# A change to a kernel

A Trainium2 kernel in raw Bass for eight cores. Each change is traced through the code before it is run; then its result is given, and at the end why.

## The inputs

From the reference program:

~~~python
kernel_name = 'mk_prb_d1_jaxref_2048_062567'
def setup_inputs(seed: int = 0):
    np.random.seed(seed)
    _w = jnp.asarray
    def _L0_attn_setup():
        import jax, jax.numpy as jnp
        import numpy as np
        N_HEAD = 16
        RMS_EPS = 1.1920929e-07
        def _rotate_half(u):
            u1 = u[..., ::2]
            u2 = u[..., 1::2]
            return jnp.stack((-u2, u1), axis=-1).reshape(u.shape)
        def _rope_sin_cos(T, D):
            inv_freq = 1.0 / 10000.0 ** (jnp.arange(0, D, 2, dtype=jnp.float32) / D)
            t = jnp.arange(T, dtype=jnp.float32)
            freqs = t[:, None] * inv_freq[None, :]
            sin = jnp.repeat(jnp.sin(freqs), 2, axis=-1)
            cos = jnp.repeat(jnp.cos(freqs), 2, axis=-1)
            return (sin[None, None], cos[None, None])
        def _rms_norm(u):
            return u * jax.lax.rsqrt(jnp.mean(u * u, axis=-1, keepdims=True) + RMS_EPS)
        key = jax.random.key(seed)
        k1, k2, k3 = jax.random.split(key, 3)
        B, T, C = (2, 2048, 2048)
        x = jax.random.normal(k1, (B, T, C), dtype=jnp.float32)
        W_qkv = jax.random.normal(k2, (3 * C, C), dtype=jnp.float32) * 0.02
        W_o = jax.random.normal(k3, (C, C), dtype=jnp.float32) * 0.02
        return {'x': x, 'W_qkv': W_qkv, 'W_o': W_o}
    _L0_attn_in = _L0_attn_setup()
    def _L0_ffn_setup():
        import jax, jax.numpy as jnp
        import numpy as np
        NUM_EXPERTS = 32
        TOP_K = 4
        HIDDEN = 2048
        INTER = 768
        key = jax.random.key(seed)
        k1, k2, k3, k4 = jax.random.split(key, 4)
        hidden_states = jax.random.normal(k1, (4, 512, HIDDEN), dtype=jnp.float32)
        gate = jax.random.normal(k2, (HIDDEN, NUM_EXPERTS), dtype=jnp.float32) * 0.02
        gate_up_proj = jax.random.normal(k3, (NUM_EXPERTS, HIDDEN, 2 * INTER), dtype=jnp.float32) * 0.02
        down_proj = jax.random.normal(k4, (NUM_EXPERTS, INTER, HIDDEN), dtype=jnp.float32) * 0.02
        return {'hidden_states': hidden_states, 'gate': gate, 'gate_up_proj': gate_up_proj, 'down_proj': down_proj}
    _L0_ffn_in = _L0_ffn_setup()
    _d = {
        "L0_attn_x": _L0_attn_in["x"],
        "L0_attn_W_qkv": _L0_attn_in["W_qkv"],
        "L0_attn_W_o": _L0_attn_in["W_o"],
        "L0_ffn_gate": _L0_ffn_in["gate"],
        "L0_ffn_gate_up_proj": _L0_ffn_in["gate_up_proj"],
        "L0_ffn_down_proj": _L0_ffn_in["down_proj"],
    }
    _x0 = _d["L0_attn_x"]
    _d["L0_attn_x"] = jax.random.normal(jax.random.fold_in(jax.random.key(seed), 1), (4, 2048, 2048), dtype=_x0.dtype)
    del _x0
    return _d
~~~

## The kernel

This version passes the check below. Parts that the changes do not touch are left out, as marked.

~~~python
import numpy as np
import ml_dtypes
import concourse.bass as bass
import concourse.mybir as mybir
from concourse.bass_utils import run_bass_kernel_spmd
F32 = mybir.dt.float32
BF16 = mybir.dt.bfloat16
U32 = mybir.dt.uint32
I32 = mybir.dt.int32
AF = mybir.ActivationFunctionType
ALU = mybir.AluOpType
AX = mybir.AxisListType
P = 128
D = 2048
H = 16
HD = 128
TOWN = 1024
TSEQ = 2048
NE = 32
FI = 768
KD = D // P
KF = FI // P
NT = TOWN // P
NTS = TSEQ // P
NB = 2 * NE
NPC = 6
PW = 6144
# ... lines 28 to 34 stand in the diff
SB_TOP = 229344
def attention_steps():
# ... lines 37 to 47 left out
def expert_steps():
    out = [("TX", 0, 0)]
    for e in range(NE):
# ... lines 51 to 58 left out
                ("HT", m, 0), piece_step(m, 4), piece_step(x, 2)]
        if e + 1 < NE:
# ... lines 61 to 67 stand in the diff
    every = [i for i, st in enumerate(exp) if st[0] != "TX"]
    slots, ends = every[:-SPARE], every[-NT:]
    out, pos = list(att[:LEAD]), LEAD
# ... lines 71 to 81 left out
SCHED = schedule()
ENTS = [(g, half * NT + i, max(0, (i - 4 * g) * P), i >= 4 * g)
        for g in range(2) for i in range(4 * g + 4) for half in range(2)]
ENTS = [en for g in range(2) for en in ENTS if en[0] == g]
# ... lines 86 to 93 left out
        for half in range(2):
            m["LN", i, half] = (nm % 4, nm // 4)
            nm += 1
    for kind, u, v in SCHED:
# ... lines 98 to 120 left out
MU, AU, AF_COUNT = bank_uses()
GU_ORDER = [(u, v) for kind, u, v in SCHED if kind == "GU"]
def build_nc():
    nc = bass.Bass("TRN2", target_bir_lowering=False)
    x_d = nc.dram_tensor("x_tiles", [NTS, P, D], F32, kind="ExternalInput")
    watt_d = nc.dram_tensor("watt", [64, P, 2048], F32, kind="ExternalInput")
# ... lines 127 to 141 stand in the diff
        esz = {BF16: 2, F32: 4, U32: 4, I32: 4}[dtype]
        nbytes = int(np.prod(shape[1:])) * esz
        assert SB_BASE + off + nbytes <= SB_TOP, (name, off, nbytes)
        return nc.alloc_sbuf_tensor_at(name, shape, dtype, offset=SB_BASE + off)
    xnT = at("xnT", [P, KD * TSEQ], BF16, 0)
    resid = at("resid", [P, NT * D], F32, 0)
    RING = 65536
    ring = [at(f"ring{i}", [P, PW], BF16, RING + i * 12288) for i in range(NR)]
    WR = RING + NR * 12288
    wring = [at(f"wring{i}", [P, 2048], BF16, WR + i * 4096) for i in range(NW)]
    AT = WR + NW * 4096
    vbuf = at("vbuf", [P, NTS * 256], BF16, AT)
# ... lines 154 to 161 left out
    rope = at("rope_sb", [P, 2 * TSEQ], BF16, AT + 25600)
# ... lines 163 to 165 left out
    M0 = C0 + 2048
    xT = [at(f"xT{i}", [P, D], BF16, M0 + i * 4096) for i in range(2)]
    yb = [at(f"yb{i}", [P, D // 2], F32, M0 + 8192 + i * 4096) for i in range(2)]
    xg = at("xg", [P, D], BF16, M0 + 16384)
    hb = [at(f"hb{i}", [P, FI], BF16, M0 + 20480 + i * 1536) for i in range(2)]
    hT = at("hT", [P, FI], BF16, M0 + 23552)
    gs = [at(f"gs{i}", [P, 192], F32, M0 + 25088 + i * 768) for i in range(2)]
    sl = [at(f"sl{i}", [P, 192], F32, M0 + 26624 + i * 768) for i in range(2)]
# ... lines 174 to 182 stand in the diff
    identb = at("identb", [P, P], BF16, C1)
    permb = at("permb", [P, P], BF16, C1 + 256)
# ... lines 185 to 196 stand in the diff
    r_eq = at("r_eq", [P, 256], F32, RT + 1024)
    r_c = at("r_c", [P, 256], F32, RT + 2048)
    r_oh = [at(f"r_oh{j}", [P, 256], F32, RT + 3072 + 1024 * j) for j in range(4)]
# ... lines 200 to 211 left out
    r_xe = at("r_xe", [P, 32], F32, RT + 9856)
    r_v = at("r_v", [P, 256], F32, RT + 9984)
    r_v4 = at("r_v4", [P, 32], F32, RT + 11008)
# ... lines 215 to 220 stand in the diff
    PA = [ES.enter_context(nc.psum_tensor(f"PA{i}", [P, 512], F32)) for i in range(4)]
    PMb = [t[:].bitcast(BF16) for t in PM]
    sem = lambda n: ES.enter_context(nc.semaphore(n))
    m_full = [sem(f"m_full{i}") for i in range(4)]
    m_free = [sem(f"m_free{i}") for i in range(4)]
    a_full = [sem(f"a_full{i}") for i in range(4)]
    a_free = [sem(f"a_free{i}") for i in range(4)]
    c_const = sem("c_const")
    c_rope = sem("c_rope")
    c_id = sem("c_id")
    c_fc = sem("c_fc")
# ... lines 232 to 238 stand in the diff
    rt_ex = sem("rt_ex")
    rt_m = sem("rt_m")
# ... lines 241 to 249 stand in the diff
    sum_dve = sem("sum_dve")
    sq_act = sem("sq_act")
# ... lines 252 to 269 left out
    def xcols(k, c0, n):
        return xnT[:, k * TSEQ + c0: k * TSEQ + c0 + n]
    def x_half(half, i):
        return xnT[:].rearrange("p (k t) -> p k t", t=TSEQ)[:, 8 * half:8 * half + 8, i * P:(i + 1) * P]
# ... lines 274 to 280 stand in the diff
        if kind == "W":
            return 48 + 4 * u + v
# ... lines 283 to 291 left out
    def m_read(engine, *key):
        bank, n = MU[key]
        engine.wait_ge(m_free[bank], n + 1)
    def a_filled(engine, *key):
        engine.wait_ge(a_full[AU[key][0]], AF_COUNT[key])
    def a_read(engine, *key):
        bank, n = AU[key]
        engine.wait_ge(a_free[bank], n + 1)
    def pe_ln(tensor, i):
        tensor.wait_ge(ln_out, i + 1)
        for half in range(2):
            bank, n = MU["LN", i, half]
            if n:
# ... lines 305 to 330 stand in the diff
        if tt == 0:
            for w in (w0, w0 + 1):
                tensor.wait_ge(w_in[w % NW], w_count(w))
        if n:
            tensor.wait_ge(a_free[bank], n)
        for s in range(2):
            for k in range(KD):
                mm = tensor.matmul(out=PA[bank][:, s * 256:(s + 1) * 256],
                                   lhsT=xcols(k, (2 * tt + s) * P, P),
                                   rhs=wring[(w0 + k // 8) % NW][:, (k % 8) * 256:(k % 8 + 1) * 256],
                                   start=(k == 0), stop=(k == KD - 1))
        mm.then_inc(a_full[bank], 1)
# ... lines 343 to 346 left out
    def pe_ssq(tensor, h, t):
        bank, n = AU["SS", h, t]
        if n:
            tensor.wait_ge(a_free[bank], n)
# ... lines 351 to 361 left out
        bank, n = AU["Q", h, t]
# ... lines 363 to 370 left out
        g, kt, c0, masked = ENTS[t]
# ... lines 372 to 403 left out
        bank, n = AU["W", og, tb]
# ... lines 405 to 415 left out
        for half in range(2):
# ... lines 417 to 430 left out
    def pe_gu(tensor, b, i):
# ... lines 432 to 435 left out
        bank, n = MU["GU", b, i]
        tensor.wait_ge(m_free[bank], n)
        for k in range(KD):
            mm = tensor.matmul(out=PM[bank][:, 0:384], lhsT=xT[b % 2][:, k * P:(k + 1) * P],
                               rhs=buf[:, k * 384:(k + 1) * 384], start=(k == 0), stop=(k == KD - 1))
        mm.then_inc(m_full[bank], 1)
    def pe_ht(tensor, b):
        for i in range(4):
            m_read(tensor, "GU", b, i)
        bank, n = MU["HT", b, 0]
        tensor.wait_ge(m_free[bank], n)
# ... lines 447 to 449 left out
        tr.then_inc(m_full[bank], 1)
    def pe_dn(tensor, b, i):
# ... lines 452 to 454 left out
        for c in range(2):
            bank, n = MU["DN", b, 2 * i + c]
            tensor.wait_ge(m_free[bank], n)
            for j in range(KF):
                mm = tensor.matmul(out=PM[bank][:], lhsT=hT[:, j * P:(j + 1) * P],
                                   rhs=buf[:, j * 1024 + c * 512: j * 1024 + (c + 1) * 512],
                                   start=(j == 0), stop=(j == KF - 1))
# ... lines 462 to 479 stand in the diff
                pe_q(tensor, u, v)
            elif kind == "QP":
# ... lines 482 to 503 left out
    def act_rstd(scalar, h, t):
        bank, n = AU["SS", h, t]
        a_filled(scalar, "SS", h, t)
        scalar.activation(out=rbln[:], in_=PA[bank][:], func=AF.Ln,
                          bias=fconst[:, 1:2], scale=1.0 / HD).then_inc(a_free[bank], 1)
# ... lines 509 to 520 left out
        bank, n = AU["Q", h, t]
        a_filled(scalar, "Q", h, t)
        scalar.copy(out=q_sb[t % 2][:], in_=PA[bank][:]).then_inc(qk_ev, 1)
    def act_s(scalar, h, c):
        if 2 * c == GEND[0] + 1:
            act_sf(scalar, h, 0)
        for t in (2 * c, 2 * c + 1):
            g, kt, c0, masked = ENTS[t]
# ... lines 529 to 532 left out
            scalar.activation(out=attnT[t % 4][:, c0:512], in_=PA[bank][:, c0:512],
                              func=AF.Exp).then_inc(a_free[bank], 1)
    def act_sf(scalar, h, g):
        bank, n = AU["DE", h, g]
        scalar.wait_ge(av_pe, NEN * h + GEND[g] + 1)
        scalar.drain()
        scalar.activation(out=rbln[:], in_=PA[bank][:], func=AF.Ln).then_inc(a_free[bank], 1)
# ... lines 540 to 542 left out
        scalar.activation(out=rstd[:], in_=rbln[:], func=AF.Exp, scale=-1.0).then_inc(den_rb, 1)
    def act_gu(scalar, b, i, q):
# ... lines 545 to 552 left out
        scalar.activation(out=s[:], in_=s[:], func=AF.Exp, scale=-1.0).then_inc(silu_act, 1)
    def act_dn(scalar, b, i):
        bank, n = MU["DN", b, 2 * i]
# ... lines 556 to 563 stand in the diff
        scalar.dma_start(out=permb[:], in_=constb_d[1]).then_inc(c_const, 16)
# ... lines 565 to 610 stand in the diff
                act_q(scalar, u, v)
# ... lines 612 to 620 left out
            elif kind == "TX":
                bank, n = MU["TX", u, 1]
                scalar.wait_ge(m_full[bank], n + 1)
                scalar.copy(out=xT[u % 2][:, 8 * P:16 * P], in_=PMb[bank]).then_inc(m_free[bank], 1)
# ... lines 625 to 629 left out
        for s in range(2 * NT):
            half, tb = s // NT, s % NT
# ... lines 632 to 637 left out
    def v3(t, n=32):
        return t[:].rearrange("p (a b) -> p a b", b=n)
    def inner(ap, shape):
        return ap.unsqueeze(2).to_broadcast(shape)
    def outer(ap, shape):
        return ap.unsqueeze(1).to_broadcast(shape)
    def route_top4(vector):
        s832 = [P, 8, 32]
        iota = rtc[:, 0:32]
# ... lines 647 to 675 left out
        for tb in range(NT):
            vector.drain()
            add = vector.tensor_tensor(out=r_mc[:, (tb + 1) * 32:(tb + 2) * 32], in0=r_mc[:, tb * 32:(tb + 1) * 32],
                                       in1=r_m[:, tb * 32:(tb + 1) * 32], op=ALU.add)
        add.then_inc(rt_m, 1)
        vector.tensor_reduce(out=r_s[:], in_=m4, axis=AX.X, op=ALU.add)
# ... lines 682 to 688 stand in the diff
        s832 = [P, 8, 32]
# ... lines 690 to 770 left out
        vector.tensor_scalar(out=r_i[3][:], in0=r_i[1][:], scalar1=127, scalar2=None, op0=ALU.bitwise_and)
        vector.drain()
# ... lines 773 to 799 stand in the diff
        vector.drain()
        vector.tensor_tensor(out=qa[t % 2][:], in0=q_sb[t % 2][:], in1=rope[:, tg * 512:(tg + 1) * 512],
                             op=ALU.mult)
    def dve_rot(vector, h, t):
        tg = t if t < 2 else t - 2
        bank, n = AU["Q", h, t]
        vector.wait_ge(perm_pe, 6 * h + t + 1)
        vector.tensor_tensor(out=qb[:], in0=PA[bank][:], in1=rope[:, TSEQ + tg * 512:TSEQ + (tg + 1) * 512],
                             op=ALU.mult).then_inc(a_free[bank], 1)
        vector.drain()
        vector.tensor_add(out=qa[t % 2][:], in0=qa[t % 2][:], in1=qb[:]).then_inc(sum_dve, 1)
    def dve_norm(vector, h, t):
        dst, c0 = (qf, t * 512) if t < 2 else (kf, (t - 2) * 512)
        vector.wait_ge(ss_rstd, 6 * h + t + 1)
        vector.drain()
        vector.tensor_tensor(out=dst[:, c0:c0 + 512], in0=qa[t % 2][:], in1=rstd[:],
                             op=ALU.mult).then_inc(qk_out, 1)
# ... lines 817 to 822 left out
    def dve_s(vector, h, c):
        for t in (2 * c, 2 * c + 1):
            g, kt, c0, masked = ENTS[t]
            if masked:
                half = kt // NT
                bank, n = AU["SC", h, t]
                vector.wait_ge(a_free[bank], n + 1)
                vector.tensor_mul(out=attnT[t % 4][:, c0:c0 + P], in0=attnT[t % 4][:, c0:c0 + P],
                                  in1=maskm[:, half * P:(half + 1) * P]).then_inc(mk_dve, 1)
    def dve_sf(vector, h, g):
        bank, n = AU["AV", h, g]
# ... lines 834 to 836 left out
        vector.tensor_tensor(out=atst[g][:], in0=PA[bank][:], in1=rstd[:],
                             op=ALU.mult).then_inc(a_free[bank], 1)
    def dve_gate(vector, b, i, q):
        bank, n = MU["GU", b, i]
        vector.wait_ge(m_full[bank], n + 1)
        vector.tensor_scalar(out=gs[q % 2][:], in0=PM[bank][:, 0:192], scalar1=-80.0, scalar2=None,
                             op0=ALU.max).then_inc(gs_dve, 1)
    def dve_hidden(vector, b, i, q):
        bank, n = MU["GU", b, i]
# ... lines 846 to 849 left out
        vector.tensor_tensor(out=hb[b % 2][:, i * 192:(i + 1) * 192], in0=gs[q % 2][:],
                             in1=PM[bank][:, 192:384], op=ALU.mult).then_inc(m_free[bank], 1)
    def dve_dn(vector, b, i):
        bank, n = MU["DN", b, 2 * i + 1]
# ... lines 854 to 862 stand in the diff
        vector.drain()
        cols = slice(tb * D + og * 512, tb * D + og * 512 + 512)
        vector.tensor_tensor(out=resid[:, cols], in0=resid[:, cols], in1=PA[bank][:],
                             op=ALU.add).then_inc(a_free[bank], 1)
    def dve_sum(vector, s):
        half, tb = s // NT, s % NT
        vector.wait_ge(y4_in[s % 3], 16 * (s // 3 + 1))
# ... lines 870 to 888 stand in the diff
                elif late[0] == "QS":
                    dve_norm(vector, late[1], 5)
                else:
# ... lines 892 to 897 stand in the diff
                dve_norm(vector, u, 4)
# ... lines 899 to 915 left out
            elif kind == "TX":
                bank, n = MU["TX", u, 0]
                vector.wait_ge(m_full[bank], n + 1)
                vector.tensor_copy(out=xT[u % 2][:, 0:8 * P], in_=PMb[bank]).then_inc(m_free[bank], 1)
# ... lines 920 to 923 left out
            elif kind == "HT":
                bank, n = MU["HT", u, 0]
                vector.wait_ge(m_full[bank], n + 1)
                vector.tensor_copy(out=hT[:], in_=PMb[bank][:, 0:FI]).then_inc(m_free[bank], 1)
            elif kind == "DN":
                dve_dn(vector, u, v)
    bound = {}
    def load_piece(gpsimd, n):
        e, i = n // NPC, n % NPC
        if e == NE - 1 and i >= 4:
            gpsimd.indirect_dma_start(
                out=ring[n % NR][:], out_offset=None, in_=wall_d[:],
                in_offset=bass.IndirectOffsetOnAxis(ap=widx[:, i * 33 + NE:i * 33 + NE + 1], axis=0),
                bounds_check=bound[NE * NPC * P], oob_is_err=False).then_inc(r_in[n % NR], 16)
        else:
            gpsimd.dma_start(out=ring[n % NR][:],
                             in_=wall_d[n * P:(n + 1) * P, :]).then_inc(r_in[n % NR], 16)
    def load_other(gpsimd, n):
        e, i = n // NPC, n % NPC
        gpsimd.indirect_dma_start(
            out=ring[n % NR][:], out_offset=None, in_=wall_d[:],
            in_offset=bass.IndirectOffsetOnAxis(ap=widx[:, i * 33 + e:i * 33 + e + 1], axis=0),
            bounds_check=bound[NE * NPC * P], oob_is_err=False).then_inc(rx_in[n % NR], 16)
    def load_w(gpsimd, w):
        gpsimd.dma_start(out=wring[w % NW][:], in_=watt_d[w]).then_inc(w_in[w % NW], 16)
# ... lines 949 to 961 stand in the diff
        buf, landed, count = wo_buffer(j)
        gpsimd.dma_start(out=buf[:], in_=watt_d[48 + j]).then_inc(landed, 16)
    def w_ended(kind, u, v):
        if kind == "V" and v == NTS // 2 - 1:
            return [w_piece("V", u, 0), w_piece("V", u, 1)]
        if kind == "Q" and v in (1, 5):
# ... lines 968 to 1004 stand in the diff
            if kind in ("V", "Q", "W"):
# ... lines 1006 to 1014 left out
            elif kind == "TX":
                bank, n = MU["TX", u, 1]
                if u + 1 < NB:
                    gpsimd.wait_ge(m_full[bank], n + 1)
                    gather_x(gpsimd, u + 1)
            elif kind in ("GU", "DN"):
                piece = NPC * (u // 2) + (v if kind == "GU" else 4 + v)
                bank, n = MU[("GU", u, v) if kind == "GU" else ("DN", u, 2 * v + 1)]
                gpsimd.wait_ge(m_full[bank], n + 1)
# ... lines 1024 to 1033 left out
            scatter_y(gpsimd, late[0], late[1])
    def run_sync(sync):
# ... lines 1036 to 1046 stand in the diff
                sync.dma_start(out=ao_d[h][:, g * 512:(g + 1) * 512], in_=atst[g][:]).then_inc(at_st[g], 16)
        sync.dma_start(out=resid[:].rearrange("p (tb d) -> p tb d", d=D),
                       in_=x_d[:].rearrange("tb p d -> p tb d")[:, 0:NT, :]).then_inc(res_in, 16)
# ... lines 1050 to 1053 left out
        bank, n = MU["DN", NB - 1, 3]
        sync.wait_ge(m_full[bank], n + 1)
        sync.wait_ge(y_sc[0], 16 * NB)
        for s in range(2 * NT):
            half, tb = s // NT, s % NT
            if s == 2:
                sync.wait_ge(y_sc[1], 16 * NB)
# ... lines 1061 to 1075 left out
def _host_tables():
# ... lines 1077 to 1079 left out
    rope, masks = {}, {}
    for par in (0, 1):
        blocks = [2 * b + par for b in range(NT)] + [2 * b + 1 - par for b in range(NT)]
        pos = np.concatenate([np.arange(B * P, (B + 1) * P) for B in blocks]).astype(np.float64)
        fr = invr[:, None] * pos[None, :]
        rope[par] = np.stack([np.cos(fr), np.sin(fr)]).astype(ml_dtypes.bfloat16)
        masks[par] = np.stack([tri, np.full((P, P), float(par), dtype=np.float32)]).astype(ml_dtypes.bfloat16)
# ... lines 1087 to 1090 left out
    constb = np.stack([np.eye(P, dtype=np.float32), perm, np.ones((P, P), dtype=np.float32),
                       (np.arange(P)[:, None] < np.arange(P)[None, :]).astype(np.float32)]).astype(ml_dtypes.bfloat16)
    fconst = np.tile(np.array([[LN_EPS, RMS_EPS, -0.5 * np.log(HD), 0.0, 1.0, 0.0, 0.0, 0.0]],
                              dtype=np.float32), (P, 1))
# ... lines 1095 to 1098 left out
    return np.ascontiguousarray(np.concatenate([w, d], axis=1)).reshape(NE * NPC * P, PW)
# ... lines 1100 to 1112 left out
def _route_tables():
    rtc = np.zeros((P, 64), dtype=np.float32)
# ... lines 1115 to 1127 stand in the diff
    watt = _attention_pieces(np.asarray(L0_attn_W_qkv, dtype=np.float32), np.asarray(L0_attn_W_o, dtype=np.float32))
# ... lines 1129 to 1135 stand in the diff
        s, par = c // 2, c % 2
# ... lines 1137 to 1144 stand in the diff
    in_maps = make_in_maps(L0_attn_x, L0_attn_W_qkv, L0_attn_W_o, L0_ffn_gate,
                           L0_ffn_gate_up_proj, L0_ffn_down_proj)
# ... lines 1147 to 1149 left out
    for c in range(8):
        s, par = c // 2, c % 2
# ... lines 1152 to 1155 left out
~~~

## The check

Each version is built for the chip and then run in the instruction-level simulator with its race detector on. The run must end, and the outputs must be finite and agree with the reference within bounds. A version can fail by a data race, a semaphore race, a deadlock, NaN or inf, wrong values, a read of memory that it has not written, or a refusal by the build. The simulator fills memory that was never written with NaN and refuses most reads of bytes that still belong to an earlier tile. The race detector takes semaphore waits and drains, with what follows from them, as order. Queue order serves between TensorE's matmuls and transposes, except in the row-tile case below; on another engine it does not order a compute instruction's write after an earlier compute instruction's read, whatever the distance. It also counts as data races, when nothing orders them, two engines on one PSUM bank and 32-partition quadrant, reads included; two matmuls from different row tiles of one tiling mode into one bank and quadrant; and two Pool instructions in which different Q7 cores both read or both write the same 16 partitions, the cores being counted from each operand's start partition. A wait on an engine's compute instruction covers its earlier compute instructions. Most reads of SBUF or PSUM bytes last written under another tensor's name are refused, padding included.

## Change 1, to the kernel above

~~~diff
--- before.py
+++ after.py
@@ -28,7 +28,10 @@
 NR = 5
 NW = 4
 NX = 7
+XBUF = [0, 1, 2, 3, 4, 5, 6, 0, 1, 2, 4, 5, 6, 0, 1, 2]
+NTMP = 7
 FAR = 1 << 20
+FAR_TOK = 1 << 18
 LN_EPS = 1e-5
 RMS_EPS = 1.1920929e-07
 SB_BASE = 16512
@@ -61,7 +64,7 @@
             out.append(("TX", m + 2, 0))
         out += [piece_step(m, 5), piece_step(x, 3)]
     return out + [("HT", NB - 1, 0), piece_step(NB - 1, 4), piece_step(NB - 1, 5)]
-LEAD = 16
+LEAD = 4
 SPARE = 22
 def schedule():
     att, exp, wo = attention_steps(), expert_steps(), output_steps()
@@ -127,15 +130,13 @@
     gate_d = nc.dram_tensor("gate", [D, 32], F32, kind="ExternalInput")
     wall_d = nc.dram_tensor("wall", [NE * NPC * P, PW], F32, kind="ExternalInput")
     rtc_d = nc.dram_tensor("rtc", [P, 64], F32, kind="ExternalInput")
-    tokc_d = nc.dram_tensor("tokc", [P, 128], U32, kind="ExternalInput")
-    tab0_d = nc.dram_tensor("tab0", [P * NB, 4], U32, kind="ExternalInput")
+    routec_d = nc.dram_tensor("routec", [P, 192], BF16, kind="ExternalInput")
     rope_d = nc.dram_tensor("rope", [2, P, TSEQ], BF16, kind="ExternalInput")
     mask_d = nc.dram_tensor("maskm", [2, P, P], BF16, kind="ExternalInput")
     constb_d = nc.dram_tensor("constb", [4, P, P], BF16, kind="ExternalInput")
     fconst_d = nc.dram_tensor("fconst", [P, 8], F32, kind="ExternalInput")
     ao_d = nc.dram_tensor("ao_scr", [H, P, TOWN], BF16)
     xn_d = nc.dram_tensor("xn_scr", [TOWN, D], BF16)
-    tab_d = nc.dram_tensor("tab_scr", [P * NB, 4], U32)
     y4_d = [nc.dram_tensor(f"y4_scr{i}", [4 * TOWN, D // 2], F32) for i in range(2)]
     out_d = nc.dram_tensor("out", [NT, P, D], F32, kind="ExternalOutput")
     def at(name, shape, dtype, off):
@@ -174,9 +175,9 @@
     y4b = [at(f"y4b{i}", [P, 2 * D], F32, off) for i, off in enumerate((RING, RING + 16384, M0))]
     wend = [at(f"wend{i}", [P, 2048], BF16, RING + 32768 + i * 4096) for i in range(7)]
     xstage = [at(f"xstage{i}", [P, D], F32, off) for i, off in enumerate(
-        (M0, M0 + 8192, AT, AT + 25600, RING + 36864, RING + 45056, RING + 53248))]
+        (M0 + 8192, M0, AT + 25600, AT, RING + 36864, RING + 45056, RING + 53248))]
     xn_tmp = [at(f"xn_tmp{i}", [P, D], BF16, off) for i, off in enumerate(
-        (M0 + 16384, M0 + 20480, WR + 8192, WR + 12288))]
+        (M0 + 16384, M0 + 20480, WR + 8192, WR + 12288, RING + 24576, RING + 28672, RING + 32768))]
     lnst = [at(f"lnst{i}", [P, 24], F32, C0 + i * 96) for i in range(2)]
     lnrow = [at(f"lnrow{i}", [P, 8], F32, C0 + 256 + i * 32) for i in range(4)]
     C1 = M0 + 28160
@@ -185,12 +186,12 @@
     onesb2d = at("onesb2d", [P, P], BF16, C1 + 512)
     trib = at("trib", [P, P], BF16, C1 + 768)
     maskm = at("maskm_sb", [P, 2 * P], BF16, C1 + 1024)
-    tabS = at("tabS", [P, 4 * NB], U32, C1 + 1536)
+    tabS = at("tabS", [P, 2 * NB], U32, C1 + 1536)
     widx = at("widx", [P, 6 * 33], U32, C1 + 2560)
     rtc = at("rtc_sb", [P, 64], F32, C1 + 3360)
     fconst = at("fconst_sb", [P, 8], F32, C1 + 3680)
-    pay = at("pay", [P, 128], U32, C1 + 3712)
-    rowi = at("rowi", [P, 32], U32, C1 + 4224)
+    routec = at("routec_sb", [P, 192], BF16, C1 + 3712)
+    w4 = at("w4", [P, 32], F32, C1 + 4096)
     gateb = at("gateb", [P, KD * 32], BF16, C1 + 4352)
     RT = AT + 8192
     r_w = at("r_w", [P, 256], F32, RT)
@@ -215,6 +216,11 @@
     r_i = [at(f"r_i{i}", [P, 32], I32, RT + 11136 + 128 * i) for i in range(4)]
     r_f = [at(f"r_f{i}", [P, 32], F32, RT + 11648 + 128 * i) for i in range(4)]
     r_big = at("r_big", [P, 1024], F32, RT + 12288)
+    t_pl = [at(f"t_pl{i}", [P, 1024], BF16, off) for i, off in enumerate((RT, RT + 12288))]
+    t_bl = [at(f"t_bl{i}", [P, 512], BF16, off) for i, off in enumerate((RT + 2048, RT + 14336))]
+    t_val = [at(f"t_val{i}", [P, 1024], BF16, off) for i, off in enumerate((RT + 3072, RT + 15360))]
+    t_i = [at(f"t_i{i}", [P, NB], I32, RT + 5120 + 256 * i) for i in range(2)]
+    t_f = [at(f"t_f{i}", [P, NB], F32, RT + 5632 + 256 * i) for i in range(3)]
     from contextlib import ExitStack
     ES = ExitStack()
     PM = [ES.enter_context(nc.psum_tensor(f"PM{i}", [P, 512], F32)) for i in range(4)]
@@ -232,7 +238,7 @@
     x_in = [sem(f"x_in{i}") for i in range(NX)]
     ln_mean = sem("ln_mean")
     ln_out = sem("ln_out")
-    xs_st = [sem(f"xs_st{i}") for i in range(4)]
+    xs_st = [sem(f"xs_st{i}") for i in range(NTMP)]
     gate_in = sem("gate_in")
     rt_pe = sem("rt_pe")
     rt_sub = sem("rt_sub")
@@ -241,9 +247,8 @@
     rk_pe = sem("rk_pe")
     rt_tab = sem("rt_tab")
     rt_in = sem("rt_in")
-    tab_pre = sem("tab_pre")
-    tab_sc = sem("tab_sc")
-    tab_in = sem("tab_in")
+    tab_dve = sem("tab_dve")
+    tab_pe = sem("tab_pe")
     w_in = [sem(f"w_in{i}") for i in range(NW)]
     qk_ev = sem("qk_ev")
     perm_pe = sem("perm_pe")
@@ -274,7 +279,18 @@
     def half_in(bank):
         return PMb[bank].rearrange("p (k t) -> p k t", t=P)
     def ln_evac_act(i, half):
-        return i >= NT or (half == 1 and i % 2 == 1)
+        return i >= NT or half == 1
+    ACT_STATS = (10, 12, 13, 14, 15)
+    def ln_mean_count(i):
+        return sum(1 for j in range(i + 1) if j not in ACT_STATS)
+    def tmp_of(i):
+        return i if i < NTMP else 1 + (i - NTMP) % 3
+    def before(of, i):
+        return max((j for j in range(i) if of(j) == of(i)), default=None)
+    def x_count(i):
+        return 16 * sum(1 for j in range(i + 1) if XBUF[j] == XBUF[i])
+    def xs_count(i):
+        return 16 * sum(1 for j in range(min(i + 1, NT)) if tmp_of(j) == tmp_of(i))
     def w_piece(kind, u, v):
         if kind == "V":
             return 6 * u + v
@@ -305,26 +321,35 @@
                 tensor.wait_ge(m_free[bank], n)
             for k in range(8):
                 tr = tensor.transpose(out=PMb[bank][:, k * P:(k + 1) * P],
-                                      in_=xn_tmp[i % 4][:, (8 * half + k) * P:(8 * half + k + 1) * P],
+                                      in_=xn_tmp[tmp_of(i)][:, (8 * half + k) * P:(8 * half + k + 1) * P],
                                       identity=identb[:])
             tr.then_inc(m_full[bank], 1)
     def pe_x_ready(tensor, i):
         for half in range(2):
             m_read(tensor, "LN", i, half)
-    def pe_logits(tensor):
-        tensor.wait_ge(gate_in, 16)
-        for tb in range(NT):
-            for k in range(KD):
-                mm = tensor.matmul(out=PA[3][:, tb * 32:(tb + 1) * 32], lhsT=xcols(k, tb * P, P),
-                                   rhs=gateb[:, k * 32:(k + 1) * 32],
-                                   start=(k == 0), stop=(k == KD - 1))
-        mm.then_inc(rt_pe, 1)
+    def pe_logits(tensor, tb):
+        if tb == 0:
+            tensor.wait_ge(gate_in, 16)
+        pe_x_ready(tensor, tb)
+        for k in range(KD):
+            mm = tensor.matmul(out=PA[3][:, tb * 32:(tb + 1) * 32], lhsT=xcols(k, tb * P, P),
+                               rhs=gateb[:, k * 32:(k + 1) * 32],
+                               start=(k == 0), stop=(k == KD - 1))
+        if tb == NT - 1:
+            mm.then_inc(rt_pe, 1)
     def pe_ranks(tensor):
         tensor.wait_ge(rt_m, 1)
         tensor.matmul(out=PA[2][:, 0:256], lhsT=trib[:], rhs=r_m[:], start=True, stop=False)
         tensor.matmul(out=PA[2][:, 0:256], lhsT=onesb2d[:], rhs=r_mc[:, 0:256], start=False, stop=True)
         tensor.matmul(out=PA[2][:, 256:288], lhsT=onesb2d[:], rhs=r_mc[:, 256:288],
                       start=True, stop=True).then_inc(rk_pe, 1)
+    def pe_table(tensor, c):
+        tensor.wait_ge(tab_dve, c + 1)
+        for m in range(8):
+            mm = tensor.matmul(out=PA[3][:, 256:384], lhsT=t_pl[c % 2][:, m * P:(m + 1) * P],
+                               rhs=t_val[c % 2][:, m * P:(m + 1) * P],
+                               start=(c == 0 and m == 0), stop=(c == 3 and m == 7))
+        mm.then_inc(tab_pe, 1)
     def pe_v(tensor, p, tt):
         bank, n = AU["V", p, tt]
         w0 = w_piece("V", p, 0)
@@ -462,18 +487,29 @@
             mm.then_inc(m_full[bank], 1)
     def run_tensor(tensor):
         tensor.wait_ge(c_id, 16)
-        for i in range(NTS):
+        for i in range(NT):
             pe_ln(tensor, i)
-            if i == 9:
-                pe_x_ready(tensor, 6)
-                pe_x_ready(tensor, 7)
-                pe_logits(tensor)
-            if i == 11:
-                tensor.wait_ge(c_const, 16 * 4)
-                pe_ranks(tensor)
+            if i >= 1:
+                pe_logits(tensor, i - 1)
+        pe_logits(tensor, NT - 1)
+        pe_v(tensor, 0, 0)
+        pe_ln(tensor, 8)
+        pe_v(tensor, 0, 1)
+        pe_ln(tensor, 9)
+        tensor.wait_ge(c_const, 16 * 4)
+        pe_ranks(tensor)
+        pe_v(tensor, 0, 2)
+        pe_ln(tensor, 10)
+        pe_v(tensor, 0, 3)
+        pe_ln(tensor, 11)
+        pe_ln(tensor, 12)
+        for c in range(4):
+            pe_table(tensor, c)
+        for i in range(13, NTS):
+            pe_ln(tensor, i)
         pe_x_ready(tensor, NTS - 2)
         pe_x_ready(tensor, NTS - 1)
-        for kind, u, v in SCHED:
+        for kind, u, v in SCHED[LEAD:]:
             if kind == "V":
                 pe_v(tensor, u, v)
             elif kind == "Q":
@@ -556,8 +592,45 @@
         scalar.wait_ge(m_full[bank], n + 1)
         if b >= 1:
             scalar.wait_ge(y_sc[i], 16 * b)
-        scalar.activation(out=yb[i][:, 0:512], in_=PM[bank][:], func=AF.Copy,
-                          scale=tabS[:, 4 * b + 2:4 * b + 3].bitcast(F32)).then_inc(m_free[bank], 1)
+        scalar.copy(out=yb[i][:, 0:512], in_=PM[bank][:]).then_inc(m_free[bank], 1)
+    def act_v(scalar, p, tt):
+        bank, n = AU["V", p, tt]
+        a_filled(scalar, "V", p, tt)
+        scalar.copy(out=vbuf[:, tt * 512:(tt + 1) * 512], in_=PA[bank][:]).then_inc(a_free[bank], 1)
+    def act_ln(scalar, i):
+        row, x, tmp = lnrow[i % 4], xstage[XBUF[i]], xn_tmp[tmp_of(i)]
+        prev = before(tmp_of, i)
+        if prev is not None:
+            bank, n = MU["LN", prev, 1]
+            scalar.wait_ge(m_full[bank], n + 1)
+            if prev < NT:
+                scalar.wait_ge(xs_st[tmp_of(i)], xs_count(prev))
+        if i in ACT_STATS:
+            scalar.wait_ge(x_in[XBUF[i]], x_count(i))
+            scalar.drain()
+            scalar.activation(out=tmp[:], in_=x[:], func=AF.Copy, accum_out=row[:, 0:1])
+            scalar.drain()
+            scalar.activation(out=row[:, 2:3], in_=row[:, 0:1], func=AF.Copy, scale=-1.0 / D)
+            scalar.drain()
+            scalar.activation(out=tmp[:], in_=x[:], func=AF.Square, bias=row[:, 2:3], accum_out=row[:, 1:2])
+            scalar.drain()
+            scalar.activation(out=row[:, 3:4], in_=row[:, 1:2], func=AF.Ln, bias=fconst[:, 0:1], scale=1.0 / D)
+        else:
+            scalar.wait_ge(ln_mean, ln_mean_count(i))
+            scalar.activation(out=row[:, 3:4], in_=row[:, 1:2], func=AF.Ln, bias=fconst[:, 0:1])
+        scalar.drain()
+        scalar.activation(out=row[:, 3:4], in_=row[:, 3:4], func=AF.Exp, scale=-0.5)
+        scalar.drain()
+        scalar.activation(out=row[:, 4:5], in_=row[:, 2:3], func=AF.Copy, scale=row[:, 3:4])
+        scalar.drain()
+        scalar.activation(out=tmp[:], in_=x[:], func=AF.Identity,
+                          bias=row[:, 4:5], scale=row[:, 3:4]).then_inc(ln_out, 1)
+    def act_ln_evac(scalar, i):
+        for half in range(2):
+            if ln_evac_act(i, half):
+                bank, n = MU["LN", i, half]
+                scalar.wait_ge(m_full[bank], n + 1)
+                scalar.copy(out=x_half(half, i), in_=half_in(bank)).then_inc(m_free[bank], 1)
     def run_scalar(scalar):
         scalar.dma_start(out=trib[:], in_=constb_d[3]).then_inc(c_const, 16)
         scalar.dma_start(out=onesb2d[:], in_=constb_d[2]).then_inc(c_const, 16)
@@ -565,46 +638,31 @@
         scalar.dma_start(out=maskm[:].rearrange("p (j t) -> p j t", t=P),
                          in_=mask_d[:].rearrange("j p t -> p j t")).then_inc(c_const, 16)
         scalar.dma_start(out=rtc[:], in_=rtc_d[:]).then_inc(rt_in, 16)
-        scalar.dma_start(out=pay[:], in_=tokc_d[:]).then_inc(rt_in, 16)
-        scalar.dma_start(out=tab_d[:], in_=tab0_d[:]).then_inc(tab_pre, 16)
+        scalar.dma_start(out=routec[:], in_=routec_d[:]).then_inc(rt_in, 16)
         scalar.wait_ge(c_fc, 16)
-        for i in range(NTS + 1):
-            if i < NTS:
-                row = lnrow[i % 4]
-                scalar.wait_ge(ln_mean, i + 1)
-                scalar.activation(out=row[:, 3:4], in_=row[:, 1:2], func=AF.Ln, bias=fconst[:, 0:1])
-                scalar.drain()
-                scalar.activation(out=row[:, 3:4], in_=row[:, 3:4], func=AF.Exp, scale=-0.5)
-                scalar.drain()
-                scalar.activation(out=row[:, 4:5], in_=row[:, 2:3], func=AF.Copy, scale=row[:, 3:4])
-                if i >= 4:
-                    bank, n = MU["LN", i - 4, 1]
-                    scalar.wait_ge(m_full[bank], n + 1)
-                    if i - 4 < NT:
-                        scalar.wait_ge(xs_st[i % 4], 16 * ((i - 4) // 4 + 1))
-                scalar.drain()
-                scalar.activation(out=xn_tmp[i % 4][:], in_=xstage[i % NX][:], func=AF.Identity,
-                                  bias=row[:, 4:5], scale=row[:, 3:4]).then_inc(ln_out, 1)
-                if i < NT:
-                    scalar.wait_ge(ln_out, i + 1)
-                    scalar.dma_start(out=xn_d[i * P:(i + 1) * P, :], in_=xn_tmp[i % 4][:]).then_inc(xs_st[i % 4], 16)
-                if i == NTS - 2:
-                    scalar.dma_start(out=rope[:, 0:TSEQ], in_=rope_d[0]).then_inc(c_rope, 16)
-                    scalar.dma_start(out=rope[:, TSEQ:2 * TSEQ], in_=rope_d[1]).then_inc(c_rope, 16)
-            for half in range(2):
-                if i >= 1 and ln_evac_act(i - 1, half):
-                    bank, n = MU["LN", i - 1, half]
-                    scalar.wait_ge(m_full[bank], n + 1)
-                    scalar.copy(out=x_half(half, i - 1), in_=half_in(bank)).then_inc(m_free[bank], 1)
-            if i == 11:
+        for i in range(NTS):
+            act_ln(scalar, i)
+            if i < NT:
+                scalar.wait_ge(ln_out, i + 1)
+                scalar.dma_start(out=xn_d[i * P:(i + 1) * P, :], in_=xn_tmp[tmp_of(i)][:]
+                                 ).then_inc(xs_st[tmp_of(i)], 16)
+            if i >= 1 and i != NT:
+                act_ln_evac(scalar, i - 1)
+            if i == NT - 1:
+                act_ln_evac(scalar, i)
+            if i == NT:
                 scalar.wait_ge(rt_sub, 1)
                 scalar.activation(out=r_w[:], in_=r_w[:], func=AF.Exp).then_inc(rt_ex, 1)
+            if 9 <= i < 9 + LEAD:
+                act_v(scalar, 0, i - 9)
+        scalar.wait_ge(ln_out, NTS)
+        scalar.dma_start(out=rope[:, 0:TSEQ], in_=rope_d[0]).then_inc(c_rope, 16)
+        scalar.dma_start(out=rope[:, TSEQ:2 * TSEQ], in_=rope_d[1]).then_inc(c_rope, 16)
+        act_ln_evac(scalar, NTS - 1)
         q = 0
-        for kind, u, v in SCHED:
+        for kind, u, v in SCHED[LEAD:]:
             if kind == "V":
-                bank, n = AU["V", u, v]
-                a_filled(scalar, "V", u, v)
-                scalar.copy(out=vbuf[:, v * 512:(v + 1) * 512], in_=PA[bank][:]).then_inc(a_free[bank], 1)
+                act_v(scalar, u, v)
             elif kind == "Q":
                 if (u, v) == (0, 0):
                     scalar.wait_ge(rt_tab, 1)
@@ -682,7 +740,7 @@
         vector.drain()
         vector.reciprocal(out=r_s[:], in_=r_s[:])
         vector.drain()
-        vector.tensor_tensor(out=pay[:].bitcast(F32).rearrange("p (a j f) -> p a j f", j=4, f=4)[:, :, :, 2],
+        vector.tensor_tensor(out=w4[:].rearrange("p (a j) -> p a j", j=4),
                              in0=m4, in1=inner(r_s[:], [P, 8, 4]), op=ALU.mult)
         vector.tensor_scalar(out=r_e4[:], in0=r_e4[:], scalar1=64.0, scalar2=None, op0=ALU.add)
     def route_places(vector):
@@ -773,27 +831,60 @@
         vector.tensor_tensor(out=r_f[2][:], in0=r_f[1][:], in1=r_f[2][:], op=ALU.add)
         vector.tensor_copy(out=r_f[0][:], in_=r_i[3][:])
         vector.drain()
-        vector.scalar_tensor_tensor(out=rowi[:], in0=r_f[0][:], scalar=float(NB), in1=r_f[2][:],
-                                    op0=ALU.mult, op1=ALU.add).then_inc(rt_tab, 1)
-    def dve_ln(vector, i):
-        if i < NTS:
-            row = lnrow[i % 4]
-            vector.wait_ge(x_in[i % NX], 16 * (i // NX + 1))
-            if i >= 4:
-                vector.wait_ge(ln_out, i - 3)
-            for c in range(4):
-                vector.bn_stats(out=lnst[i % 2][:, 6 * c:6 * c + 6], in_=xstage[i % NX][:, c * 512:(c + 1) * 512])
+    def route_table(vector):
+        s8 = [P, 8, 2, NB]
+        iota, values = routec[:, 64:192], routec[:, 0:64].rearrange("p (m c) -> p m c", c=2)
+        for c in range(4):
+            if c >= 2:
+                vector.wait_ge(tab_pe, c - 1)
+            m0 = 8 * c
+            vector.tensor_tensor(out=v3(t_pl[c % 2], P), in0=outer(iota, [P, 8, P]),
+                                 in1=inner(r_f[0][:, m0:m0 + 8], [P, 8, P]), op=ALU.is_equal)
+            vector.tensor_tensor(out=v3(t_bl[c % 2], NB), in0=outer(iota[:, 0:NB], [P, 8, NB]),
+                                 in1=inner(r_f[2][:, m0:m0 + 8], [P, 8, NB]), op=ALU.is_equal)
             vector.drain()
-            vector.bn_aggr(out=row[:, 0:2], in_=lnst[i % 2][:])
-            vector.drain()
-            vector.tensor_scalar(out=row[:, 2:3], in0=row[:, 0:1], scalar1=-1.0, scalar2=None,
-                                 op0=ALU.mult).then_inc(ln_mean, 1)
-        if i >= 2:
-            for half in range(2):
-                if not ln_evac_act(i - 2, half):
-                    bank, n = MU["LN", i - 2, half]
-                    vector.wait_ge(m_full[bank], n + 1)
-                    vector.tensor_copy(out=x_half(half, i - 2), in_=half_in(bank)).then_inc(m_free[bank], 1)
+            vector.tensor_tensor(out=t_val[c % 2][:].rearrange("p (m c b) -> p m c b", c=2, b=NB),
+                                 in0=v3(t_bl[c % 2], NB).unsqueeze(2).to_broadcast(s8),
+                                 in1=values[:, m0:m0 + 8, :].unsqueeze(3).to_broadcast(s8),
+                                 op=ALU.mult).then_inc(tab_dve, 1)
+        vector.wait_ge(tab_pe, 4)
+        vector.drain()
+        c0, c1 = PA[3][:, 256:256 + NB], PA[3][:, 256 + NB:256 + 2 * NB]
+        vector.tensor_copy(out=t_i[0][:], in_=c1)
+        vector.tensor_scalar(out=t_f[0][:], in0=c0, scalar1=1.0, scalar2=-float(FAR_TOK), op0=ALU.min, op1=ALU.mult)
+        vector.scalar_tensor_tensor(out=t_f[1][:], in0=c1, scalar=32.0, in1=t_f[0][:], op0=ALU.mult, op1=ALU.add)
+        vector.drain()
+        vector.tensor_scalar(out=t_i[1][:], in0=t_i[0][:], scalar1=3, scalar2=None, op0=ALU.bitwise_and)
+        vector.tensor_tensor(out=t_f[1][:], in0=t_f[1][:], in1=c0, op=ALU.add)
+        vector.drain()
+        vector.tensor_copy(out=t_f[0][:], in_=t_i[1][:])
+        vector.drain()
+        vector.scalar_tensor_tensor(out=t_f[1][:], in0=t_f[0][:], scalar=-32.0, in1=t_f[1][:], op0=ALU.mult, op1=ALU.add)
+        vector.drain()
+        vector.scalar_tensor_tensor(out=t_f[2][:], in0=t_f[1][:], scalar=4.0, in1=t_f[0][:], op0=ALU.mult, op1=ALU.add)
+        vector.drain()
+        vector.tensor_scalar(out=tabS[:, NB:2 * NB], in0=t_f[2][:], scalar1=float(4 * (FAR_TOK - 1)), scalar2=None,
+                             op0=ALU.add)
+        vector.tensor_scalar(out=tabS[:, 0:NB], in0=t_f[1][:], scalar1=float(FAR_TOK - 1), scalar2=None,
+                             op0=ALU.add).then_inc(rt_tab, 1)
+    def dve_stats(vector, i):
+        row, x = lnrow[i % 4], xstage[XBUF[i]]
+        vector.wait_ge(x_in[XBUF[i]], x_count(i))
+        if i >= 4:
+            vector.wait_ge(ln_out, i - 3)
+        for c in range(4):
+            vector.bn_stats(out=lnst[i % 2][:, 6 * c:6 * c + 6], in_=x[:, c * 512:(c + 1) * 512])
+        vector.drain()
+        vector.bn_aggr(out=row[:, 0:2], in_=lnst[i % 2][:])
+        vector.drain()
+        vector.tensor_scalar(out=row[:, 2:3], in0=row[:, 0:1], scalar1=-1.0, scalar2=None,
+                             op0=ALU.mult).then_inc(ln_mean, 1)
+    def dve_ln_evac(vector, i):
+        for half in range(2):
+            if not ln_evac_act(i, half):
+                bank, n = MU["LN", i, half]
+                vector.wait_ge(m_full[bank], n + 1)
+                vector.tensor_copy(out=x_half(half, i), in_=half_in(bank)).then_inc(m_free[bank], 1)
     def dve_cos(vector, h, t):
         tg = t if t < 2 else t - 2
         vector.wait_ge(qk_ev, 6 * h + t + 1)
@@ -854,9 +945,7 @@
         vector.wait_ge(m_full[bank], n + 1)
         if b >= 1:
             vector.wait_ge(y_sc[i], 16 * b)
-        vector.tensor_scalar(out=yb[i][:, 512:1024], in0=PM[bank][:],
-                             scalar1=tabS[:, 4 * b + 2:4 * b + 3].bitcast(F32), scalar2=None,
-                             op0=ALU.mult).then_inc(m_free[bank], 1)
+        vector.tensor_copy(out=yb[i][:, 512:1024], in_=PM[bank][:]).then_inc(m_free[bank], 1)
     def dve_w(vector, og, tb):
         bank, n = AU["W", og, tb]
         a_filled(vector, "W", og, tb)
@@ -870,19 +959,25 @@
         cols = slice(tb * D + half * 1024, tb * D + half * 1024 + 1024)
         for j in range(4):
             vector.drain()
-            add = vector.tensor_tensor(out=resid[:, cols], in0=resid[:, cols],
-                                       in1=y4b[s % 3][:, j * 1024:(j + 1) * 1024], op=ALU.add)
+            add = vector.scalar_tensor_tensor(out=resid[:, cols], in0=y4b[s % 3][:, j * 1024:(j + 1) * 1024],
+                                              scalar=w4[:, 4 * tb + j:4 * tb + j + 1], in1=resid[:, cols],
+                                              op0=ALU.mult, op1=ALU.add)
         add.then_inc(cmb_dve, 1)
     def run_vector(vector):
-        for i in range(12):
-            dve_ln(vector, i)
+        for i in range(NT):
+            dve_stats(vector, i)
+            if i >= 2:
+                dve_ln_evac(vector, i - 2)
+        dve_stats(vector, 8)
+        dve_ln_evac(vector, NT - 2)
+        dve_ln_evac(vector, NT - 1)
+        dve_stats(vector, 9)
         route_top4(vector)
-        for i in range(12, NTS):
-            dve_ln(vector, i)
+        dve_stats(vector, 11)
         route_places(vector)
-        vector.wait_ge(c_rope, 32)
+        route_table(vector)
         q, late, sums = 0, None, 0
-        for kind, u, v in SCHED:
+        for kind, u, v in SCHED[LEAD:]:
             if late is not None:
                 if late[0] == "GU":
                     dve_hidden(vector, late[1], late[2], q - 1)
@@ -892,6 +987,8 @@
                     dve_sf(vector, late[1], late[2])
                 late = None
             if kind == "Q":
+                if (u, v) == (0, 0):
+                    vector.wait_ge(c_rope, 32)
                 dve_q(vector, u, v)
             elif kind == "QP":
                 dve_rot(vector, u, 5)
@@ -949,13 +1046,13 @@
     def gather_x(gpsimd, b):
         gpsimd.indirect_dma_start(
             out=xg[:], out_offset=None, in_=xn_d[:],
-            in_offset=bass.IndirectOffsetOnAxis(ap=tabS[:, 4 * b:4 * b + 1], axis=0),
+            in_offset=bass.IndirectOffsetOnAxis(ap=tabS[:, b:b + 1], axis=0),
             bounds_check=bound[TOWN], oob_is_err=False).then_inc(xg_in, 16)
     def scatter_y(gpsimd, b, i):
         m_read(gpsimd, "DN", b, 2 * i)
         m_read(gpsimd, "DN", b, 2 * i + 1)
         gpsimd.indirect_dma_start(
-            out=y4_d[i][:], out_offset=bass.IndirectOffsetOnAxis(ap=tabS[:, 4 * b + 1:4 * b + 2], axis=0),
+            out=y4_d[i][:], out_offset=bass.IndirectOffsetOnAxis(ap=tabS[:, NB + b:NB + b + 1], axis=0),
             in_=yb[i][:], in_offset=None,
             bounds_check=bound[4 * TOWN], oob_is_err=False).then_inc(y_sc[i], 16)
     def load_wo(gpsimd, j):
@@ -968,37 +1065,35 @@
             return [w_piece("Q" if v == 1 else "K", u, 0)]
         return []
     def run_gpsimd(gpsimd):
-        for rows in (TOWN, 4 * TOWN, P * NB, NE * NPC * P):
+        for rows in (TOWN, 4 * TOWN, NE * NPC * P):
             bound[rows] = gpsimd.to_reg(rows - 1)
         gpsimd.dma_start(out=gateb[:].rearrange("p (k o) -> p k o", o=32),
                          in_=gate_d[:].rearrange("(k p) o -> p k o", p=P)).then_inc(gate_in, 16)
-        gpsimd.wait_ge(x_in[7 % NX], 16 * 2)
+        gpsimd.wait_ge(x_in[XBUF[6]], x_count(6))
         load_w(gpsimd, 0)
         load_w(gpsimd, 1)
-        for n in range(3):
-            load_piece(gpsimd, n)
+        load_piece(gpsimd, 0)
+        load_piece(gpsimd, 1)
+        bank, n = MU["LN", 6, 1]
+        gpsimd.wait_ge(m_full[bank], n + 1)
+        for i in range(4, 7):
+            gpsimd.wait_ge(xs_st[i], xs_count(i))
+        load_piece(gpsimd, 2)
+        gpsimd.wait_ge(ln_out, 12)
+        load_piece(gpsimd, 3)
         gpsimd.wait_ge(ln_out, 13)
-        load_piece(gpsimd, 3)
-        gpsimd.wait_ge(ln_out, 14)
         load_piece(gpsimd, 4)
-        gpsimd.wait_ge(tab_pre, 16)
+        for i in range(NT):
+            gpsimd.wait_ge(xs_st[tmp_of(i)], xs_count(i))
         gpsimd.wait_ge(rt_tab, 1)
-        for m in range(32):
-            gpsimd.indirect_dma_start(
-                out=tab_d[:], out_offset=bass.IndirectOffsetOnAxis(ap=rowi[:, m:m + 1], axis=0),
-                in_=pay[:, 4 * m:4 * m + 4], in_offset=None,
-                bounds_check=bound[P * NB], oob_is_err=False).then_inc(tab_sc, 16)
+        gather_x(gpsimd, 0)
         for half in range(2):
             bank, n = MU["LN", NTS - 1, half]
             gpsimd.wait_ge(m_full[bank], n + 1)
         load_w(gpsimd, 2)
         load_w(gpsimd, 3)
-        gpsimd.wait_ge(tab_in, 16)
-        for i in range(4):
-            gpsimd.wait_ge(xs_st[i], 16 * (NT // 4))
-        gather_x(gpsimd, 0)
         late = None
-        for kind, u, v in SCHED:
+        for kind, u, v in SCHED[LEAD:]:
             if late is not None and kind not in ("TX", "HT"):
                 scatter_y(gpsimd, late[0], late[1])
                 late = None
@@ -1036,11 +1131,10 @@
         sync.dma_start(out=fconst[:], in_=fconst_d[:]).then_inc(c_fc, 16)
         sync.dma_start(out=identb[:], in_=constb_d[0]).then_inc(c_id, 16)
         for i in range(NTS):
-            if i >= NX:
-                sync.wait_ge(ln_out, i - NX + 1)
-            sync.dma_start(out=xstage[i % NX][:], in_=x_d[i]).then_inc(x_in[i % NX], 16)
-        sync.wait_ge(tab_sc, 16 * 32)
-        sync.dma_start(out=tabS[:], in_=tab_d[:].rearrange("(p b) f -> p (b f)", p=P)).then_inc(tab_in, 16)
+            prev = before(lambda j: XBUF[j], i)
+            if prev is not None:
+                sync.wait_ge(ln_out, prev + 1)
+            sync.dma_start(out=xstage[XBUF[i]][:], in_=x_d[i]).then_inc(x_in[XBUF[i]], 16)
         for h in range(H):
             for g in range(2):
                 a_read(sync, "AV", h, g)
@@ -1115,13 +1209,11 @@
     rtc[:, 0:32] = np.arange(32)
     rtc[:, 32] = np.arange(P)
     rtc[:, 33] = (NE - 1) * NPC * P + np.arange(P)
-    t = (np.arange(NT)[None, :, None] * P + np.arange(P)[:, None, None]) * np.ones((1, 1, 4), dtype=np.int64)
-    tokc = np.zeros((P, NT, 4, 4), dtype=np.uint32)
-    tokc[..., 0] = t
-    tokc[..., 1] = 4 * t + np.arange(4)
-    tab0 = np.zeros((P * NB, 4), dtype=np.uint32)
-    tab0[:, 0:2] = FAR
-    return rtc, tokc.reshape(P, 128), tab0
+    routec = np.zeros((P, 192), dtype=np.float32)
+    routec[:, 0:64:2] = np.arange(1, P + 1)[:, None]
+    routec[:, 1:64:2] = np.arange(32)
+    routec[:, 64:192] = np.arange(P)
+    return rtc, routec.astype(ml_dtypes.bfloat16)
 def make_in_maps(L0_attn_x, L0_attn_W_qkv, L0_attn_W_o, L0_ffn_gate,
                  L0_ffn_gate_up_proj, L0_ffn_down_proj):
     x = np.ascontiguousarray(np.asarray(L0_attn_x, dtype=np.float32))
@@ -1129,7 +1221,7 @@
     gate = np.ascontiguousarray(np.asarray(L0_ffn_gate, dtype=np.float32))
     wall = _expert_pieces(np.asarray(L0_ffn_gate_up_proj, dtype=np.float32),
                           np.asarray(L0_ffn_down_proj, dtype=np.float32))
-    rtc, tokc, tab0 = _route_tables()
+    rtc, routec = _route_tables()
     rope, masks, constb, fconst = _host_tables()
     in_maps = []
     for c in range(8):
@@ -1137,8 +1229,8 @@
         xs = x[s].reshape(NTS, P, D)
         blocks = [2 * b + par for b in range(NT)] + [2 * b + 1 - par for b in range(NT)]
         in_maps.append(dict(
-            x_tiles=np.ascontiguousarray(xs[blocks]), watt=watt, gate=gate, wall=wall, rtc=rtc, tokc=tokc,
-            tab0=tab0, rope=rope[par], maskm=masks[par], constb=constb, fconst=fconst))
+            x_tiles=np.ascontiguousarray(xs[blocks]), watt=watt, gate=gate, wall=wall, rtc=rtc, routec=routec,
+            rope=rope[par], maskm=masks[par], constb=constb, fconst=fconst))
     return in_maps
 def kernel(L0_attn_x, L0_attn_W_qkv, L0_attn_W_o, L0_ffn_gate,
            L0_ffn_gate_up_proj, L0_ffn_down_proj):
~~~

### Trace

1. The hunks in order.
   - Constants: `XBUF`, `NTMP`, `FAR_TOK`, and `LEAD` 16 to 4.
   - DRAM: `tokc`, `tab0`, `tab_scr` go; `routec` comes.
   - SBUF: `xstage` reordered, `xn_tmp` 4 to 7, `tabS` halved, `pay`/`rowi` replaced by `routec`/`w4`, and new `t_pl`, `t_bl`, `t_val`, `t_i`, `t_f` over RT.
   - Semaphores: 7 `xs_st`; `tab_dve`, `tab_pe` replace `tab_pre`, `tab_sc`, `tab_in`.
   - Helpers: `tmp_of`, `before`, `x_count`, `xs_count`, `ACT_STATS`.
   - PE: per-tile logits, `pe_table` in PA[3] columns 256:384, four V steps among the LN tiles.
   - ACT: `act_v`, `act_ln`, `act_ln_evac`; `yb` unscaled.
   - DVE: `route_table`, `dve_stats`, `dve_ln_evac`; `w4` weighting in the combine.
   - Pool, sync and host tables follow.

2. Buffer reuse in `xstage`. XBUF reuses slot 0 for tiles 0, 7, 13, slot 1 for 1, 8, 14, slot 2 for 2, 9, 15, and slots 4, 5, 6 for 4/10, 5/11, 6/12. Sync issues `sync.wait_ge(ln_out, prev + 1)`: tile 7 waits 1, tile 10 waits 5, tile 15 waits 10. `x_count(13)` is 48. Slot 3 (AT, under `vbuf`) serves tile 3 only. `act_v` writes `vbuf` from i = 9, after drains on ACT and after `ln_mean` covered the DVE read. Closed.

3. `xn_tmp` reuse. `tmp_of` gives 0..6, then 1, 2, 3, 1, 2, 3, 1, 2, 3. Tile 10 has prev 7, waits m_full of LN 7 half 1, and `xs_count(7)` = 32. Tile 11 has prev 8, which has no store. Closed by the waits at the head of `act_ln`.

4. Ring loads over these buffers. Ring 2 holds bytes 24576..36864, exactly `xn_tmp[4..6]`; `load_piece(gpsimd, 2)` follows m_full of LN 6 half 1 and `xs_st[4..6]`. Ring 3 covers `xstage[4]` and part of 5, and waits ln_out 12 (tile 11 done). Ring 4 covers the rest of 5 and all of 6, and waits 13. `wring[2..3]` wait for the last transposes. `xg` lies over `xn_tmp[0]`, used by tile 0 only; its transposes precede LN 6, and its store is awaited before `gather_x(gpsimd, 0)`. Closed.

5. Could the new PE/ACT/DVE order deadlock? `pe_logits(7)` needs both evacuations of tile 7: ACT does half 1 at i = 7 (`if i == NT - 1`), DVE does half 0 after `dve_stats(8)`. ACT at i = 8 runs `act_ln(8)`, then waits `rt_sub`, which follows those logits. `ln_mean_count(8)` = 9, and DVE has done stats 0..8. `pe_ranks` waits `rt_m`, whose producer needs `rt_ex` from ACT at i = 8. `ln_mean_count(11)` = 11 matches stats 0..9 and 11. V(0,0) is evacuated at i = 9, after LN 9 has been normalised. `pe_table` waits DVE only, and ACT through tile 15 needs at most the LN 12 transposes, which precede the tables. No cycle found.

6. ACT statistics for tiles 10, 12..15. Sum, drain, negated mean, drain, squared deviations, drain, `Ln` with `scale=1.0 / D`. Each dependent pair has a drain. Row 2 for tile 10 was last used by tile 6 on the same engine, with drains since. Closed.

7. PSUM. PA[3] holds logits in 0:256 and the table in 256:384. The table's `start` clears the bank's bits only, and logits are complete. DVE's logits reads precede `rt_m`, on which PE waited before the ranks, so table writes follow them. The V bank numbers come from left-out lines; nothing printed places V on PA[2] or PA[3], so no finding rests there.

8. RT aliases. `t_val[1]` ends at RT + 15360 + 2048 = RT + 17408 = AT + 25600, just where `xstage[2]` begins. `t_pl[0]`, `t_bl[0]`, `t_val[0]` fill RT..RT+5120; `t_i` and `t_f` lie at 5120..6400; `r_f` stays intact from 11648. The drain before `route_table` orders the old reads. For c = 2, `vector.wait_ge(tab_pe, c - 1)` waits 1, so PE has finished buffer 0. `routec` ends at C1 + 4096, where `w4` begins; `gateb` starts at C1 + 4352. Closed.

9. Table values, by hand. Column group 0 holds p+1, group 1 holds m = 4·tb + j; all are exact in BF16. A filled place gives t_f1 = 32(m − j) + p + 1 − 262144 = t + 1 − 262144; adding `FAR_TOK - 1` gives t. The second column is 4·t + j. An empty place gives 262143 and 1048572, both outside the bounds 1023 and 4095. The arithmetic is right if the order holds.

10. Order within the tail of `route_table`, one instruction at a time. After `vector.wait_ge(tab_pe, 4)` and a drain:
   - `vector.tensor_copy(out=t_i[0][:], in_=c1)`;
   - `vector.tensor_scalar(out=t_f[0][:], in0=c0, scalar1=1.0, scalar2=-float(FAR_TOK), ...)` writes `t_f[0]`;
   - `vector.scalar_tensor_tensor(out=t_f[1][:], in0=c1, scalar=32.0, in1=t_f[0][:], ...)` reads `t_f[0]`.

   Is there a drain or a wait between the last two? The next `vector.drain()` stands only after the third instruction. The writer has no `then_inc`, and the reader waits on nothing. The bytes are RT + 5632..5888, the same 64 floats on every partition.

   Does VectorE's queue order serve here? The Trainium skill's page on VectorE says the pipeline flush does not make a same-engine read-after-write safe, and that a following instruction was measured reading stale tail columns. The check takes waits and drains as order and lets queue order serve only TensorE. So this pair is unordered on every schedule.

11. The remainder of that tail. `t_i[1]` and `t_f[1] + c0` follow a drain; the copy into `t_f[0]` follows another, which also orders the earlier read of it; `t_f[1]`, `t_f[2]` and both `tabS` writes each follow a drain. In the c loop, the drain separates `t_pl`/`t_bl` from the `t_val` product. Only the step 10 pair is bare.

12. Combine and weights. `w4` is written by DVE in `route_top4` and read much later with drains between. `scalar_tensor_tensor` takes the [P,1] `w4` slice and two SBUF tensors, all from partition 0. The removed table scatter's waits go with it, and `rt_tab` now follows the last `tabS` write. Closed.

13. Weighing. Buffers, counts, ring loads and table arithmetic close. The one fault is the undrained write then read of `t_f[0]` in `route_table`. It lies on straight-line code on every core, before `rt_tab` and hence before any gather. The forecast is that the race detector reports this read-after-write on VectorE.

Verdict before the run: it fails with a data race (chance of passing: 5 in 100).

### Result

The version failed with a data race.

~~~text
RaceCondition: Single-core race (core 0)
READ(t_f0_166) without proper synchronization with prior op WRITE(t_f0_166) which is DVE instruction #200, but this READ is only synchronized with DVE instructions through #198.
Prior Instruction I-16601 : DVE TensorScalarPtr out=[dt.float32@t_f0_166_set:[[64, 128], [1, 64]]] in=[dt.float32@PA3_set+256:[[512, 128], [1, 64]], 1, -262144] op0=AluOpType.min reverse0=False op1=AluOpType.mult reverse1=False apply_transpose=False is_tensor_scalar_addr=False is_scalar_tensor_tensor=False is_tensor_tensor_scan=False negate_second_output=False 
Current Instruction I-16602 : DVE TensorScalarPtr out=[dt.float32@t_f1_167_set:[[64, 128], [1, 64]]] in=[dt.float32@PA3_set+320:[[512, 128], [1, 64]], 32, dt.float32@t_f0_166_set:[[64, 128], [1, 64]]] op0=AluOpType.mult reverse0=False op1=AluOpType.add reverse1=False apply_transpose=False is_tensor_scalar_addr=False is_scalar_tensor_tensor=True is_tensor_tensor_scan=False negate_second_output=False 
  Fi
~~~

## Trying a fix

Step 10 found this fault. `t_f0_166` is `t_f[0]`: DVE #200, I-16601, writes it from PA3 at +256, and I-16602 reads it beside PA3 at +320, ordered only through #198. The message is cut after the two instructions. A drain between them is missing.

~~~diff
--- before.py
+++ after.py
@@ -853,4 +853,5 @@
         vector.tensor_copy(out=t_i[0][:], in_=c1)
         vector.tensor_scalar(out=t_f[0][:], in0=c0, scalar1=1.0, scalar2=-float(FAR_TOK), op0=ALU.min, op1=ALU.mult)
+        vector.drain()
         vector.scalar_tensor_tensor(out=t_f[1][:], in0=c1, scalar=32.0, in1=t_f[0][:], op0=ALU.mult, op1=ALU.add)
         vector.drain()
~~~

The added drain puts the write of `t_f[0]` before its read; every later dependent pair in `route_table` already has one. It changes no semaphore count, byte or cycle of waits. The first report may have hidden a later fault: the V banks rest on left-out lines, and unfilled rows of `xg` and the new schedule with `LEAD = 4` have not yet run. The printed waits there look closed, so a pass is likely. Chance of passing: 82 in 100.

The patched version passed the check.

The pass confirms that the added `vector.drain()` ends the report and that no second fault hid behind it in the simulator; the patched version was not run on a chip. It cures the fault: the write of `t_f[0]` now completes before the read. The drain also holds the reader for the `t_i[0]` copy, which it does not need, but takes back no part of the change.

## Why change 1 failed

The deciding rule comes from the check: waits and drains order, and queue order serves only between TensorE instructions. Before the change the last `scalar_tensor_tensor` of this stretch, into `rowi`, stood behind a `vector.drain()`; the tail of `route_table` is new.

The chip could be harmed (not run): the Trainium skill's VectorE page reports a `tensor_copy` of the tail of a tile seeing the preceding op's last ≈32 bf16 columns stale. The reader here starts at the first column, not at the tail. Stale columns here would spoil the token numbers in `tabS`; this exact instruction pair is not measured there.

The trace in hindsight. Step 10 decided it, and it holds.

Step 5 is false in part where it says "ACT through tile 15 needs at most the LN 12 transposes, which precede the tables". ACT reaches tile 15 only after `act_ln_evac(scalar, i - 1)` at i = 14, which waits for the LN 13 transposes, and PE issues those after the tables. No cycle follows: `pe_table` waits on `tab_dve`, and the patched version, which keeps this order, ran to its end.

Step 6 says that row 2 "was last used by tile 6 on the same engine". DVE wrote that row for tile 6 too, in `dve_stats`. ACT's wait on `ln_mean` for tile 6 orders those writes before its own for tile 10.

Step 7 left the V banks to left-out lines. The patched version settles for the check that the remaining waits, aliases and table arithmetic hold, since it adds only one drain.

To carry over. When a chain of small VectorE instructions is written by hand, check each operand, the `in1` of a fused op included, against every earlier instruction that no drain or wait yet covers: a drain, or a semaphore wait that covers the write, must stand between the write and the read.
